# A change to a kernel

A Trainium2 kernel in raw Bass. Each change is traced through the code before it is run; then its result is given, and at the end why.

## The inputs

From the reference program:

~~~python
kernel_name = 'mk_decoder_postln_d2_seqx_r4_f53d2a'
~~~

The reference program's inputs, by name, type and shape:

~~~text
x: float32 [16, 128, 512]
ctx_2048: float32 [16, 128, 512]
pos_BxS2: int32 [16, 128]
itok_BxS_4096_4607: int32 [16, 128]
mask_BxS2_bk0: bool [16, 128]
L0_attn_A_log: float32 [512, 16]
L0_attn_x_proj_w: float32 [32, 512]
L0_attn_x_proj_b: float32 [32]
L0_attn_dt_proj_w: float32 [512, 512]
L0_attn_dt_proj_b: float32 [512]
L0_attn_out_proj_w: float32 [512, 512]
L0_attn_out_proj_b: float32 [512]
L0_xattn_Wq: float32 [2048, 512]
L0_xattn_Wk: float32 [512, 512]
L0_xattn_Wv: float32 [512, 512]
L0_xattn_Wo: float32 [512, 2048]
L0_xattn_q_norm_w: float32 [128]
L0_xattn_k_norm_w: float32 [128]
L0_ffn_W_g: float32 [2048, 512]
L0_ffn_W_u: float32 [2048, 512]
L0_ffn_W_d: float32 [512, 2048]
L1_attn_Wq: float32 [512, 512]
L1_attn_Wk: float32 [128, 512]
L1_attn_Wv: float32 [128, 512]
L1_attn_Wo: float32 [512, 512]
L1_xattn_norm_w: float32 [512]
L1_xattn_wq: float32 [512, 512]
L1_xattn_wk: float32 [512, 512]
L1_xattn_wv: float32 [512, 512]
L1_xattn_wo: float32 [512, 512]
L1_xattn_wg: float32 [512, 512]
L1_ffn_gate_w: float32 [64, 512]
L1_ffn_mask_up_w: float32 [8, 512, 8]
L1_ffn_gate_proj_w: float32 [8, 352, 512]
L1_ffn_up_proj_w: float32 [8, 352, 512]
L1_ffn_down_proj_w: float32 [8, 512, 352]
L1_ffn_inv_map: int32 [8, 8]
~~~

## The kernel

This version passes the check below. Parts that the changes do not touch are left out, as marked.

~~~python
import concourse.bass as bass
from concourse import mybir
from contextlib import ExitStack
F32 = mybir.dt.float32
BF16 = mybir.dt.bfloat16
I32 = mybir.dt.int32
U8 = mybir.dt.uint8
ALU = mybir.AluOpType
ACT = mybir.ActivationFunctionType
AX = mybir.AxisListType
P = 128
SEQS = 16
D = 512
KB = D // P
ROUND = 12582912.0
class Frame:
    def __init__(self, nc, stack):
# ... lines 18 to 23 left out
        self.X = self.sb("X", [P, SEQS, D], F32)
# ... lines 25 to 27 left out
    def sb(self, name, shape, dt, stack=None):
        return (stack or self.stack).enter_context(self.nc.sbuf_tensor(name, shape, dt))
# ... lines 30 to 40 left out
class Count:
    def __init__(self, frame, name, per=1):
        self.sem, self.per = frame.sem(name), per
    def at(self, s, n=None):
        return s * self.per + (self.per if n is None else n)
class WeightLoader:
    def __init__(self, fr, st, tag, width=2048, buffers=2):
        self.fr = fr
# ... lines 49 to 53 left out
    def add(self, dram, high, low, func=ACT.Copy):
# ... lines 55 to 58 left out
    def sync(self, sp, low_done, first=0, last=None):
# ... lines 60 to 64 left out
    def scalar(self, act, first=0, last=None):
# ... lines 66 to 68 left out
    def vector(self, eng, low_done, first=0, last=None):
# ... lines 70 to 91 left out
class LayerNorm:
    STEPS = 5
    def __init__(self, fr, st, tag, eps=1e-5):
        self.fr, self.eps = fr, eps
        self.r = fr.sb(f"{tag}_ln_r", [P, D], F32, st)
        self.stats = fr.sb(f"{tag}_ln_stats", [P, 6], F32, st)
        self.mv = fr.sb(f"{tag}_ln_mv", [P, 2], F32, st)
        self.ve = fr.sb(f"{tag}_ln_ve", [P, 1], F32, st)
        self.rstd = fr.sb(f"{tag}_ln_rstd", [P, 1], F32, st)
        self.steps = Count(fr, f"{tag}_ln_steps", self.STEPS)
        self.power = Count(fr, f"{tag}_ln_power")
        self.passed = fr.sem(f"{tag}_ln_passed")
    def vector(self, dve, s, branch, branch_free, factor=None):
        X, c = self.fr.X[:, s, :], self.steps
        if factor is None:
            dve.tensor_tensor(self.r[:, :], branch, X, ALU.add).then_inc(c.sem, 1)
        else:
            dve.scalar_tensor_tensor(self.r[:, :], branch, factor, X, ALU.mult, ALU.add).then_inc(c.sem, 1)
        dve.wait_ge(c.sem, c.at(s, 1))
        dve.sem_inc(branch_free, 1)
        self.statistics(dve, s)
    def statistics(self, dve, s):
        c = self.steps
        dve.wait_ge(c.sem, c.at(s, 1))
        dve.bn_stats(self.stats[:, :], self.r[:, :]).then_inc(c.sem, 1)
        dve.wait_ge(c.sem, c.at(s, 2))
        dve.sem_inc(self.passed, 1)
        dve.bn_aggr(self.mv[:, :], self.stats[:, :]).then_inc(c.sem, 1)
        dve.wait_ge(c.sem, c.at(s, 3))
        dve.tensor_scalar(self.ve[:, :], self.mv[:, 1:2], self.eps, None, ALU.add).then_inc(c.sem, 1)
    def vector_end(self, dve, s):
        dve.wait_ge(self.power.sem, self.power.at(s))
        dve.tensor_scalar(self.fr.X[:, s, :], self.r[:, :], self.mv[:, 0:1], self.rstd[:, 0:1],
                          ALU.subtract, ALU.mult).then_inc(self.steps.sem, 1)
        dve.wait_ge(self.steps.sem, self.steps.at(s, 5))
    def gpsimd(self, pool, s):
        pool.wait_ge(self.steps.sem, self.steps.at(s, 4))
        pool.tensor_tensor(self.rstd[:, :], self.ve[:, :], self.fr.neghalf[:, 0:1],
                           ALU.pow).then_inc(self.power.sem, 1)
class QuarterNorm:
    QS = SEQS // 4
    def __init__(self, fr, st, tag, eps=1e-5):
        self.fr, self.eps = fr, eps
        self.stats = fr.sb(f"{tag}_qn_stats", [P, self.QS, 6], F32, st)
        self.mv = fr.sb(f"{tag}_qn_mv", [P, self.QS, 2], F32, st)
        self.ve = fr.sb(f"{tag}_qn_ve", [P, self.QS], F32, st)
        self.rstd = fr.sb(f"{tag}_qn_rstd", [P, self.QS], F32, st)
        self.stat = Count(fr, f"{tag}_qn_stat", self.QS)
        self.aggr = Count(fr, f"{tag}_qn_aggr", 2)
        self.power = Count(fr, f"{tag}_qn_power")
        self.normed = Count(fr, f"{tag}_qn_normed", self.QS)
        self.passed = fr.sem(f"{tag}_qn_passed")
    def vector(self, dve, q):
        if q:
            dve.wait_ge(self.aggr.sem, self.aggr.at(q - 1))
        for s in range(self.QS):
            dve.bn_stats(self.stats[:, s, :], self.fr.X[:, self.QS * q + s, :]).then_inc(self.stat.sem, 1)
        if q:
            dve.wait_ge(self.normed.sem, self.normed.at(q - 1))
        dve.wait_ge(self.stat.sem, self.stat.at(q))
        dve.sem_inc(self.passed, 1)
        for s in range(self.QS):
            a = dve.bn_aggr(self.mv[:, s, :], self.stats[:, s, :])
        a.then_inc(self.aggr.sem, 1)
        dve.wait_ge(self.aggr.sem, self.aggr.at(q, 1))
        dve.tensor_scalar(self.ve[:, :], self.mv[:, :, 1], self.eps, None, ALU.add).then_inc(self.aggr.sem, 1)
    def gpsimd(self, pool, q):
        pool.wait_ge(self.aggr.sem, self.aggr.at(q))
        pool.tensor_tensor(self.rstd[:, :], self.ve[:, :], self.fr.neghalf[:, 0:self.QS], ALU.pow).then_inc(self.power.sem, 1)
    def vector_end(self, dve, q):
        dve.wait_ge(self.power.sem, self.power.at(q))
        for s in range(self.QS):
            X = self.fr.X[:, self.QS * q + s, :]
            dve.tensor_scalar(X, X, self.mv[:, s, 0:1], self.rstd[:, s:s + 1], ALU.subtract, ALU.mult).then_inc(self.normed.sem, 1)
class Quantizer:
    STEPS = 5
    def __init__(self, fr, st, tag, least=None):
        self.fr, self.least = fr, least
        self.amax = fr.sb(f"{tag}_q_amax", [P, 1], F32, st)
        self.s = fr.sb(f"{tag}_q_s", [P, 1], F32, st)
        self.r = fr.sb(f"{tag}_q_r", [P, 1], F32, st)
        self.t = fr.sb(f"{tag}_q_t", [P, D], F32, st)
        self.q = fr.sb(f"{tag}_q_int", [P, D], BF16, st)
        self.steps = Count(fr, f"{tag}_q_steps", 6)
        self.done = Count(fr, f"{tag}_q_done")
    def vector(self, dve, s, y, inverse):
        c = self.steps
        dve.tensor_reduce(self.amax[:, :], y, AX.X, ALU.max, apply_absolute_value=True).then_inc(c.sem, 1)
        dve.wait_ge(c.sem, c.at(s, 1))
        least = self.least if self.least is not None else 0.0
        dve.tensor_scalar(inverse, self.amax[:, :], least, 1.0 / 127.0, ALU.max, ALU.mult).then_inc(c.sem, 1)
        dve.wait_ge(c.sem, c.at(s, 2))
        dve.reciprocal(self.s[:, :], inverse).then_inc(c.sem, 1)
        dve.wait_ge(c.sem, c.at(s, 3))
        dve.tensor_scalar(self.t[:, :], y, self.s[:, 0:1], 127.0, ALU.mult, ALU.min).then_inc(c.sem, 1)
        dve.wait_ge(c.sem, c.at(s, 4))
        dve.tensor_scalar(self.t[:, :], self.t[:, :], -128.0, ROUND, ALU.max, ALU.add).then_inc(c.sem, 1)
    def scalar(self, act, s):
        act.wait_ge(self.steps.sem, self.steps.at(s, 5))
        act.activation(self.q[:, :], self.t[:, :], ACT.Copy, bias=-ROUND).then_inc(self.steps.sem, 1)
def stage_ffn(fr, w_g, w_u, w_d):
    nc = fr.nc
    H = w_g.shape[1] // KB
    CH = 4
    CW = H // CH
    with ExitStack() as st:
        sg = fr.sb("f_sg", [P, KB, H], BF16, st)
        su = fr.sb("f_su", [P, KB, H], BF16, st)
        sd = fr.sb("f_sd", [P, H // P, D], BF16, st)
        wl = WeightLoader(fr, st, "f", 2048, 4)
        wlow = fr.sem("f_wlow")
        wl.add(w_g, sg[:, :, :].rearrange("p k h -> p (k h)"), None, ACT.Sign)
        wl.add(w_u, su[:, :, :].rearrange("p k h -> p (k h)"), None, ACT.Sign)
        wl.add(w_d, sd[:, :, :].rearrange("p k h -> p (k h)"), None, ACT.Sign)
        nchunks = len(wl.chunks)
        ln = LayerNorm(fr, st, "f")
        qz = Quantizer(fr, st, "f")
        stats = fr.sb("f_stats", [P, 6], F32, st)
        mv = fr.sb("f_mv", [P, 2], F32, st)
        ve = fr.sb("f_ve", [P, 1], F32, st)
        rstd = fr.sb("f_rstd", [P, 1], F32, st)
        y = fr.sb("f_y", [P, D], F32, st)
        inv = fr.sb("f_inv", [P, 2], F32, st)
        new_inv = fr.sb("f_newinv", [P, 1], F32, st)
        qT = [fr.sb(f"f_qT{j}", [P, KB, P], BF16, st) for j in range(2)]
        silu = [fr.sb(f"f_silu{j}", [P, CW], F32, st) for j in range(2)]
        prod = [fr.sb(f"f_prod{j}", [P, CW], F32, st) for j in range(2)]
        pTh = [fr.sb(f"f_pTh{j}", [P, CW], BF16, st) for j in range(2)]
        pTl = [fr.sb(f"f_pTl{j}", [P, CW], BF16, st) for j in range(2)]
        ps_g = [fr.ps(f"f_psg{j}", [P, CW], F32, st) for j in range(2)]
        ps_u = [fr.ps(f"f_psu{j}", [P, CW], F32, st) for j in range(2)]
        ps_q = fr.ps("f_psq", [P, D], BF16, st)
        ps_t = [fr.ps(f"f_pst{j}", [P, CW], F32, st) for j in range(2)]
        ps_o = fr.ps("f_pso", [P, D], F32, st)
        inv_ready = Count(fr, "f_inv")
        pre = Count(fr, "f_pre", 4)
        pre_power = Count(fr, "f_prepow")
        q_turned = Count(fr, "f_qturned")
        qT_ready = Count(fr, "f_qTready")
        g_done = Count(fr, "f_gdone", CH)
        u_done = Count(fr, "f_udone", CH)
        silu_done = Count(fr, "f_silud", CH)
        prod_done = Count(fr, "f_prodd", CH)
        turned = Count(fr, "f_turned", CH)
        high = Count(fr, "f_high", CH)
        low = Count(fr, "f_low", CH)
        down = Count(fr, "f_down", CH)
        out_read = Count(fr, "f_outread")
        block = st.enter_context(nc.Block())
        @block.sync
        def _(sp):
            wl.sync(sp, wlow)
        @block.gpsimd
# ... lines 245 to 259 left out
        def _(dve):
# ... lines 261 to 293 left out
            def end(s):
                dve.wait_ge(down.sem, down.at(s))
                ln.vector(dve, s, ps_o[:, :], out_read.sem)
            def turn(s, p, first=False, last=False, last_x=False):
                for c in range(CH):
# ... lines 299 to 303 left out
                    if c == 1 and not first:
                        end(s - 1)
# ... lines 306 to 317 left out
            end(SEQS - 1)
# ... lines 319 to 355 left out
        def _(pe):
# ... lines 357 to 361 left out
            def up(s, c, p, first):
# ... lines 363 to 367 left out
                for w, ps, done in ((sg, ps_g[j], g_done), (su, ps_u[j], u_done)):
# ... lines 369 to 371 left out
                    mm.then_inc(done.sem, 1)
# ... lines 373 to 404 left out
def stage_moe(fr, w_router, w_groups, inv_map, expert_id, part_mask, out):
# ... lines 406 to 409 left out
    I = IB * P
    R = 3 * GE
    WCOLS = 2 * KB * I + IB * D + KB * R
# ... lines 413 to 415 left out
    with ExitStack() as st:
# ... lines 417 to 427 left out
        xs = [fr.sb(f"m_xs{j}", [P, D], F32, st) for j in range(2)]
# ... lines 429 to 452 left out
        def part(buf, kind):
            n, size = {"gate": (0, KB * I), "up": (KB * I, KB * I), "down": (2 * KB * I, IB * D),
                       "mover": (2 * KB * I + IB * D, KB * R)}[kind]
# ... lines 456 to 931 left out
def stage_xattn(fr, positions, freqs, norms, ctxT, wq, wk, wv, wo, tables):
# ... lines 933 to 936 left out
    with ExitStack() as st:
# ... lines 938 to 940 left out
        woh, wol = (fr.sb(f"a_wo{n}", [P, 16, D], BF16, st) for n in "hl")
# ... lines 942 to 948 left out
        xs = fr.sb("a_xs", [P, D], F32, st)
# ... lines 950 to 1170 left out
        def _(dve):
# ... lines 1172 to 1244 left out
            def end(s):
                dve.wait_ge(out_done.sem, out_done.at(s))
                ln.vector(dve, s, ps_o[:, :], out_read.sem)
            def turn(s, p, first=False, last=False, last_x=False):
                for g in range(4):
# ... lines 1250 to 1263 left out
                    if g == 1 and not first:
                        end(s - 1)
# ... lines 1266 to 1273 left out
            end(SEQS - 1)
# ... lines 1275 to 1389 left out
    turn(0, 0, first=True)
# ... lines 1391 to 1396 left out
class HeadCore:
    GH, HW = 4, 32
    def __init__(self, fr, st, tag, key_groups, scale):
        self.fr, self.KG, self.SCALE = fr, key_groups, scale
        sb, ps = fr.sb, fr.ps
# ... lines 1402 to 1414 left out
        self.o = sb(f"{tag}_o", [P, D], F32, st)
# ... lines 1416 to 1418 left out
        self.diag = Count(fr, f"{tag}_diag")
# ... lines 1420 to 1432 left out
    def clear(self, pool):
        for b in self.kdh + self.kdl:
            pool.memset(b[:, :, :, :], 0.0).then_inc(self.diag.sem, 1)
# ... lines 1436 to 1507 left out
def stage_bitattn(fr, w_q, w_k, w_v, w_o, rope, causal):
    nc = fr.nc
    NQ, NK = 512, 128
    with ExitStack() as st:
        ln = LayerNorm(fr, st, "b")
        core = HeadCore(fr, st, "b", 1, HeadCore.HW ** -0.5)
        quant = [Quantizer(fr, st, "b", 1e-5), Quantizer(fr, st, "bo", 1e-5)]
        qx, qo = quant
        W = fr.sb("b_w", [P, KB * (NQ + 2 * NK) + KB * D], F32, st)
        Wi = fr.sb("b_wi", [P, KB * (NQ + 2 * NK) + KB * D], BF16, st)
        sizes = [KB * NQ, KB * NK, KB * NK, KB * D]
        starts = [sum(sizes[:n]) for n in range(4)]
        wq, wk, wv, wo = (Wi[:, a:a + n].rearrange("p (k n) -> p k n", k=KB) for a, n in zip(starts, sizes))
        ones = fr.sb("b_ones", [P, P], F32, st)
# ... lines 1522 to 1586 left out
        def _(act):
# ... lines 1588 to 1596 left out
            def turned_high(n, j):
# ... lines 1598 to 1600 left out
                act.wait_ge(core.diag.sem, 4)
# ... lines 1602 to 1636 left out
        def _(dve):
# ... lines 1638 to 1642 left out
            step(dve.memset(ones[:, :], 1.0))
# ... lines 1644 to 1665 left out
            def rotate(k, j):
# ... lines 1667 to 1671 left out
                for src, m, r, heads, col, part, done, turned in (
# ... lines 1673 to 1681 left out
                    dve.scalar_tensor_tensor(rv[:, :, 16:32], sv[:, :, 0:16], sc[j][:, col:col + 1], tv[:, :, 16:32],
                                             ALU.mult, ALU.mult).then_inc(done.sem, 1)
# ... lines 1684 to 1703 left out
            def end(s):
                if late(s, 1):
                    dve.wait_ge(ln.steps.sem, ln.steps.at(s - 1))
                dve.tensor_scalar(osc[:, :], invo[:, :], sw[:, 3:4], None, ALU.mult).then_inc(oscaled.sem, 1)
                dve.wait_ge(oscaled.sem, oscaled.at(s))
                dve.wait_ge(out_done.sem, out_done.at(s))
                ln.vector(dve, s, ps_q[:, :], out_read.sem, osc[:, 0:1])
                ln.vector_end(dve, s)
            def turn(s, p, first=False, last=False, last_x=False):
                for g in range(4):
# ... lines 1714 to 1725 left out
                    if g == 3 and not first:
                        end(s - 1)
# ... lines 1728 to 1736 left out
            end(SEQS - 1)
        @block.tensor
        def _(pe):
# ... lines 1740 to 1773 left out
                pe.wait_ge(k_rot.sem, k_rot.at(n))
                pe.wait_ge(core.v_ready.sem, core.v_ready.at(n))
                pe.transpose(ps_k[:, 0:P], kr[:, :], fr.ident[:, :]).then_inc(k_turned.sem, 1)
            def turn_output(s):
                pe.wait_ge(qo.steps.sem, qo.steps.at(s))
                pe.wait_ge(xT_ready.sem, min(s + 3, SEQS) if isinstance(s, int) else xT_ready.at(s + 2))
                out = ps_x[:, 0:256].bitcast(BF16)
                for k in range(KB):
                    mm = pe.transpose(out[:, k * P:(k + 1) * P], qo.q[:, k * P:(k + 1) * P], fr.identb[:, :])
                mm.then_inc(o_turned.sem, 1)
            def branch(s):
                pe.wait_ge(oT_ready.sem, oT_ready.at(s))
                pe.wait_ge(q_mul.sem, min(s + 3, SEQS) if isinstance(s, int) else q_mul.at(s + 2))
                for k in range(KB):
                    mm = pe.matmul(ps_q[:, :], oT[:, k, :], wo[:, k, :], start=(k == 0), stop=(k == KB - 1))
                mm.then_inc(out_done.sem, 1)
            def causal_mask(out, j):
                pe.matmul(out, fr.identb[:, :], mask[:, :], start=True, stop=False)
            def turn(s, p, first=False, last=False, last_x=False):
                for g in range(4):
                    if g < 3 or not last:
                        core.scores(pe, *following(s, g, p), causal_mask)
                    core.turn_probs(pe, s, g)
                    if g:
                        core.values(pe, s, g - 1, p)
                    elif not first:
                        core.values(pe, s - 1, 3, 1 - p)
                    if g == 0 and not last:
                        project(s + 1, 1 - p)
                    if g == 1 and not first:
                        turn_output(s - 1)
                    if g == 2 and not last:
                        turn_rows(s + 1)
                    if g == 2 and not first:
                        branch(s - 1)
                    if g == 3 and not last_x:
                        turn_x(s + 2)
            pe.wait_ge(prep, 6)
            pe.matmul(ps_q[:, 0:4], ones[:, :], wsum[:, :], start=True, stop=True).then_inc(wtotal, 1)
            pe.wait_ge(wdone, 4)
            turn_x(0)
            turn_x(1)
            project(0, 0)
            turn_rows(0)
            core.scores(pe, 0, 0, 0, causal_mask)
            pipeline(turn, pe)
            core.values(pe, SEQS - 1, 3, 1)
            turn_output(SEQS - 1)
            branch(SEQS - 1)
def stage_memory(fr, ctxT, w_q, w_k, w_v, w_o, w_g, norm, mask_row, mask_col):
    nc = fr.nc
    EPS = 1e-6
    with ExitStack() as st:
        ln = LayerNorm(fr, st, "c")
        core = HeadCore(fr, st, "c", 4, 1.0)
        weights = {}
        wl = WeightLoader(fr, st, "c", 1024, 4)
        wlow = fr.sem("c_wlow")
        for n, src in (("k", w_k), ("v", w_v), ("q", w_q), ("g", w_g), ("o", w_o)):
            h, l = (fr.sb(f"c_w{n}{x}", [P, KB, D], BF16, st) for x in "hl")
            weights[n] = (h, l)
            wl.add(src, h[:, :, :].rearrange("p k n -> p (k n)"), l[:, :, :].rearrange("p k n -> p (k n)"))
        nchunks = len(wl.chunks)
        normw = fr.sb("c_norm", [P, D], F32, st)
        mrow_i = fr.sb("c_mrowi", [1, SEQS * P // 4], I32, st)
        mcol_i = fr.sb("c_mcoli", [P, SEQS // 4], I32, st)
        mrow = fr.sb("c_mrow", [1, SEQS, P], BF16, st)
        mcol = fr.sb("c_mcol", [P, SEQS], F32, st)
        one = fr.sb("c_one", [1, P], BF16, st)
        ones = fr.sb("c_ones", [P, D], F32, st)
        mcur = [fr.sb(f"c_mcur{j}", [1, 4, P], BF16, st) for j in range(2)]
        mv = [fr.sb(f"c_mv{j}", [P, 1], F32, st) for j in range(2)]
        cf = fr.sb("c_cf", [P, KB * P], F32, st)
        cTh = [fr.sb(f"c_cTh{j}", [P, KB * P], BF16, st) for j in range(2)]
        cTl = [fr.sb(f"c_cTl{j}", [P, KB * P], BF16, st) for j in range(2)]
        sq = fr.sb("c_sq", [P, D], F32, st)
        ssq = fr.sb("c_ssq", [P, 1], F32, st)
        sse = fr.sb("c_sse", [P, 1], F32, st)
        rstd = fr.sb("c_rstd", [P, 1], F32, st)
        xn = fr.sb("c_xn", [P, D], F32, st)
        nTh = [fr.sb(f"c_nTh{j}", [P, KB * P], BF16, st) for j in range(2)]
        nTl = [fr.sb(f"c_nTl{j}", [P, KB * P], BF16, st) for j in range(2)]
        krow = fr.sb("c_krow", [P, D], F32, st)
        qrow = fr.sb("c_qrow", [P, D], F32, st)
        gate = [fr.sb(f"c_gate{j}", [P, D], F32, st) for j in range(2)]
        gated = fr.sb("c_gated", [P, D], F32, st)
        oTh = fr.sb("c_oTh", [P, KB * P], BF16, st)
        oTl = fr.sb("c_oTl", [P, KB * P], BF16, st)
        ps_p = [fr.ps(f"c_psp{j}", [P, 512], F32, st) for j in range(2)]
        ps_x = fr.ps("c_psx", [P, 512], F32, st)
        loaded = fr.sem("c_loaded")
        masks = fr.sem("c_masks")
        ctx_loaded = Count(fr, "c_ctxloaded", 16)
        mcur_ready = Count(fr, "c_mcur", 2)
        c_high = Count(fr, "c_chigh")
        c_low = Count(fr, "c_clow")
        squared = Count(fr, "c_squared")
        mean_e = Count(fr, "c_meane")
        power = Count(fr, "c_power")
        xn_ready = Count(fr, "c_xn")
        n_turned = Count(fr, "c_nturned")
        n_high = Count(fr, "c_nhigh")
        n_low = Count(fr, "c_nlow")
        proj = Count(fr, "c_proj", 4)
        k_row = Count(fr, "c_krow")
        v_high = Count(fr, "c_vhigh")
        q_row = Count(fr, "c_qrow")
        g_tanh = Count(fr, "c_gexp")
        k_turned = Count(fr, "c_kturned")
        k_high = Count(fr, "c_khigh")
        q_turned = Count(fr, "c_qturned")
        q_high = Count(fr, "c_qhigh")
        g_plus = Count(fr, "c_gplus")
        g_ready = Count(fr, "c_gready")
        o_turned = Count(fr, "c_oturned")
        o_high = Count(fr, "c_ohigh")
        o_low = Count(fr, "c_olow")
        out_done = Count(fr, "c_out")
        out_gated = Count(fr, "c_outgated")
        out_free = Count(fr, "c_outfree")
        block = st.enter_context(nc.Block())
        @block.sync
        def _(sp):
            for dst, src in ((mrow_i[:, :], mask_row), (mcol_i[:, :], mask_col), (normw[:, :], norm)):
                sp.dma_start(dst, src).then_inc(loaded, 16)
            wl.sync(sp, wlow)
            def context(s):
                if late(s, 1):
                    sp.wait_ge(c_high.sem, c_high.at(s - 1))
                    sp.wait_ge(c_low.sem, c_low.at(s - 1))
                sp.dma_start(cf[:, :], ctxT[s]).then_inc(ctx_loaded.sem, 16)
            context(0)
            with sp.Fori(1, SEQS) as s:
                context(s)
        @block.gpsimd
        def _(pool):
            core.clear(pool)
            pool.memset(one[:, :], 1.0).then_inc(core.diag.sem, 1)
            pool.memset(ones[:, :], 1.0).then_inc(core.diag.sem, 1)
            pool.wait_ge(core.diag.sem, 6)
            def context_low(n, j):
                pool.wait_ge(c_high.sem, c_high.at(n))
                pool.tensor_tensor(cTl[j][:, :], cf[:, :], cTh[j][:, :], ALU.subtract).then_inc(c_low.sem, 1)
            def mask(n, j):
                if late(n, 2):
                    pool.wait_ge(core.scored.sem, core.scored.at(n - 2))
                    pool.wait_ge(core.v_ready.sem, core.v_ready.at(n - 2))
                pool.tensor_copy(mcur[j][:, :, :], mrow[:, bass.ds(n, 1), :].broadcast_to([1, 4, P])).then_inc(mcur_ready.sem, 1)
                pool.tensor_copy(mv[j][:, :], mcol[:, bass.ds(n, 1)]).then_inc(mcur_ready.sem, 1)
            def norm_power(n):
                pool.wait_ge(mean_e.sem, mean_e.at(n))
                pool.tensor_tensor(rstd[:, :], sse[:, :], fr.neghalf[:, 0:1], ALU.pow).then_inc(power.sem, 1)
            def turn(s, p, first=False, last=False, last_x=False):
                if not last_x:
                    context_low(s + 2, p)
                    norm_power(s + 2)
                if not first:
                    ln.gpsimd(pool, s - 1)
                if not last_x:
                    mask(s + 2, p)
            pool.wait_ge(masks, 5)
            for n in range(2):
                mask(n, n)
                context_low(n, n)
                norm_power(n)
            pipeline(turn, pool)
            ln.gpsimd(pool, SEQS - 1)
        @block.scalar
        def _(act):
            wl.scalar(act)
            def context_high(n, j):
                act.wait_ge(ctx_loaded.sem, ctx_loaded.at(n))
                if late(n, 2):
                    act.wait_ge(proj.sem, proj.at(n - 2))
                act.activation(cTh[j][:, :], cf[:, :], ACT.Copy).then_inc(c_high.sem, 1)
            def squares(n):
                if late(n, 1):
                    act.wait_ge(mean_e.sem, mean_e.at(n - 1))
                    act.wait_ge(squared.sem, squared.at(n - 1))
                act.activation(sq[:, :], fr.X[:, n, :], ACT.Square, accum_out=ssq[:, :]).then_inc(squared.sem, 1)
            def high(dst, src, before, at, done):
                act.wait_ge(before.sem, before.at(at))
                act.activation(dst, src, ACT.Copy).then_inc(done.sem, 1)
            def values(n, j):
                act.wait_ge(proj.sem, proj.at(n, 2))
                act.wait_ge(mcur_ready.sem, mcur_ready.at(n))
                act.activation(core.vh[j][:, :], ps_p[1][:, :], ACT.Copy, scale=mv[j][:, 0:1]).then_inc(v_high.sem, 1)
            def keys(n, j):
                act.wait_ge(proj.sem, proj.at(n, 1))
                if late(n, 1):
                    act.wait_ge(k_turned.sem, k_turned.at(n - 1))
                act.activation(krow[:, :], ps_p[0][:, :], ACT.Copy).then_inc(k_row.sem, 1)
                values(n, j)
            def queries(n, j):
                act.wait_ge(proj.sem, proj.at(n, 3))
                if late(n, 1):
                    act.wait_ge(q_turned.sem, q_turned.at(n - 1))
                act.activation(qrow[:, :], ps_p[0][:, :], ACT.Copy, scale=HeadCore.HW ** -0.5).then_inc(q_row.sem, 1)
            def gates(n, j):
                act.wait_ge(proj.sem, proj.at(n, 4))
                if late(n, 2):
                    act.wait_ge(out_gated.sem, out_gated.at(n - 2))
                act.activation(gate[j][:, :], ps_p[1][:, :], ACT.Tanh, scale=0.5).then_inc(g_tanh.sem, 1)
            def keys_high(n, j):
                act.wait_ge(k_turned.sem, k_turned.at(n))
                act.wait_ge(core.diag.sem, 5)
                for h in range(4):
                    rows = slice(32 * h, 32 * h + 32)
                    a = act.activation(core.kdh[j][rows, :, h, :], ps_x[rows, :].rearrange("p (c t) -> p c t", c=4), ACT.Copy)
                a.then_inc(k_high.sem, 1)
            def turn(s, p, first=False, last=False, last_x=False):
                for g in range(4):
                    core.high_part(act, s, g)
                    if g < 3 or not last:
                        core.exponentials(act, *following(s, g, p))
                    if g == 0:
                        if not last:
                            keys(s + 1, 1 - p)
                        if not last_x:
                            squares(s + 2)
                            context_high(s + 2, p)
                        if not first:
                            high(oTh[:, :], ps_x[:, :], o_turned, s - 1, o_high)
                    if g == 1 and not last:
                        keys_high(s + 1, 1 - p)
                        queries(s + 1, 1 - p)
                    if g == 2 and not last:
                        high(core.qTh[1 - p][:, :, :].rearrange("p g t -> p (g t)"), ps_x[:, :], q_turned, s + 1, q_high)
                        gates(s + 1, 1 - p)
                    if g == 3 and not last_x:
                        high(nTh[p][:, :], ps_x[:, :], n_turned, s + 2, n_high)
            for n in range(2):
                context_high(n, n)
                squares(n)
            for n in range(2):
                high(nTh[n][:, :], ps_x[:, :], n_turned, n, n_high)
            keys(0, 0)
            queries(0, 0)
            gates(0, 0)
            keys_high(0, 0)
            high(core.qTh[0][:, :, :].rearrange("p g t -> p (g t)"), ps_x[:, :], q_turned, 0, q_high)
            core.exponentials(act, 0, 0, 0)
            pipeline(turn, act)
            high(oTh[:, :], ps_x[:, :], o_turned, SEQS - 1, o_high)
        @block.vector
        def _(dve):
            dve.wait_ge(loaded, 48)
            dve.tensor_copy(mcol[:, :], mcol_i[:, :].bitcast(U8)).then_inc(masks, 1)
            dve.tensor_scalar(mrow[:, :, :].rearrange("p s t -> p (s t)"), mrow_i[:, :].bitcast(U8), 1e30, -1e30, ALU.mult, ALU.add).then_inc(masks, 4)
            wl.vector(dve, wlow)
            def norm_mean(n):
                dve.wait_ge(squared.sem, squared.at(n))
                if late(n, 1):
                    dve.wait_ge(power.sem, power.at(n - 1))
                dve.tensor_scalar(sse[:, :], ssq[:, :], 1.0 / D, EPS, ALU.mult, ALU.add).then_inc(mean_e.sem, 1)
            def norm_apply(n):
                dve.wait_ge(power.sem, power.at(n))
                if late(n, 1):
                    dve.wait_ge(n_turned.sem, n_turned.at(n - 1))
                dve.scalar_tensor_tensor(xn[:, :], fr.X[:, n, :], rstd[:, 0:1], normw[:, :], ALU.mult, ALU.mult).then_inc(xn_ready.sem, 1)
            def low(dst, src, high, before, at, done):
                dve.wait_ge(before.sem, before.at(at))
                dve.tensor_tensor(dst, src, high, ALU.subtract).then_inc(done.sem, 1)
            def values(n, j):
                dve.wait_ge(v_high.sem, v_high.at(n))
                dve.scalar_tensor_tensor(core.vl[j][:, :], ps_p[1][:, :], mv[j][:, 0:1], core.vh[j][:, :],
                                         ALU.mult, ALU.subtract).then_inc(core.v_ready.sem, 1)
            def keys_low(n, j):
                dve.wait_ge(k_high.sem, k_high.at(n))
                for h in range(4):
                    rows = slice(32 * h, 32 * h + 32)
                    a = dve.tensor_tensor(core.kdl[j][rows, :, h, :], ps_x[rows, :].rearrange("p (c t) -> p c t", c=4),
                                          core.kdh[j][rows, :, h, :], ALU.subtract)
                a.then_inc(core.k_ready.sem, 1)
            def gate_branch(s, p):
                dve.wait_ge(out_done.sem, out_done.at(s))
                if late(s, 1):
                    dve.wait_ge(out_free.sem, out_free.at(s - 1))
                dve.wait_ge(g_tanh.sem, g_tanh.at(s))
                dve.scalar_tensor_tensor(gated[:, :], gate[p][:, :], 1.0, ps_p[0][:, :], ALU.add, ALU.mult).then_inc(out_gated.sem, 1)
            def end(s):
                dve.wait_ge(out_gated.sem, out_gated.at(s))
                ln.vector(dve, s, gated[:, :], out_free.sem, 0.5)
                ln.vector_end(dve, s)
            def turn(s, p, first=False, last=False, last_x=False):
                for g in range(4):
                    if g < 3 or not last:
                        core.maxima(dve, *following(s, g, p)[:2])
                    if g == 0:
                        if not first:
                            core.divide(dve, s - 1, 1 - p)
                        if not last:
                            values(s + 1, 1 - p)
                        if not last_x:
                            norm_mean(s + 2)
                        if not first:
                            low(oTl[:, :], ps_x[:, :], oTh[:, :], o_high, s - 1, o_low)
                    if g == 1 and not last:
                        keys_low(s + 1, 1 - p)
                    if g == 1 and not first:
                        gate_branch(s - 1, 1 - p)
                    if g == 1:
                        core.low_part(dve, s, g)
                    if g == 1 and not first:
                        end(s - 1)
                    if g == 2 and not last:
                        low(core.qTl[1 - p][:, :, :].rearrange("p g t -> p (g t)"), ps_x[:, :],
                            core.qTh[1 - p][:, :, :].rearrange("p g t -> p (g t)"), q_high, s + 1, core.q_ready)
                    if g == 2 and not last_x:
                        norm_apply(s + 2)
                    if g == 3 and not last_x:
                        low(nTl[p][:, :], ps_x[:, :], nTh[p][:, :], n_high, s + 2, n_low)
                    if g != 1:
                        core.low_part(dve, s, g)
            for n in range(2):
                norm_mean(n)
                norm_apply(n)
            for n in range(2):
                low(nTl[n][:, :], ps_x[:, :], nTh[n][:, :], n_high, n, n_low)
            values(0, 0)
            keys_low(0, 0)
            low(core.qTl[0][:, :, :].rearrange("p g t -> p (g t)"), ps_x[:, :],
                core.qTh[0][:, :, :].rearrange("p g t -> p (g t)"), q_high, 0, core.q_ready)
            core.maxima(dve, 0, 0)
            pipeline(turn, dve)
            core.divide(dve, SEQS - 1, 1)
            low(oTl[:, :], ps_x[:, :], oTh[:, :], o_high, SEQS - 1, o_low)
            gate_branch(SEQS - 1, 1)
            end(SEQS - 1)
        @block.tensor
        def _(pe):
            def product(out, a, w, done):
                for k in range(KB):
                    cols = slice(k * P, (k + 1) * P)
                    mm = three(pe, out, (a[0][:, cols], a[1][:, cols]), (w[0][:, k, :], w[1][:, k, :]), k == 0, k == KB - 1)
                mm.then_inc(done.sem, 1)
            def turn_rows(rows, done):
                for k in range(KB):
                    mm = pe.transpose(ps_x[:, k * P:(k + 1) * P], rows[:, k * P:(k + 1) * P], fr.ident[:, :])
                mm.then_inc(done.sem, 1)
            def keys(n, j):
                pe.wait_ge(c_low.sem, c_low.at(n))
                if late(n, 1):
                    pe.wait_ge(g_tanh.sem, g_tanh.at(n - 1))
                product(ps_p[0][:, :], (cTh[j], cTl[j]), weights["k"], proj)
            def values(n, j):
                product(ps_p[1][:, :], (cTh[j], cTl[j]), weights["v"], proj)
            def queries(n, j):
                pe.wait_ge(n_low.sem, n_low.at(n))
                if late(n, 2):
                    pe.wait_ge(out_gated.sem, out_gated.at(n - 2))
                pe.wait_ge(k_row.sem, k_row.at(n))
                product(ps_p[0][:, :], (nTh[j], nTl[j]), weights["q"], proj)
            def gates(n, j):
                pe.wait_ge(core.v_ready.sem, core.v_ready.at(n))
                product(ps_p[1][:, :], (nTh[j], nTl[j]), weights["g"], proj)
            def turn_keys(n):
                pe.wait_ge(k_row.sem, k_row.at(n))
                if late(n, 2):
                    pe.wait_ge(o_low.sem, o_low.at(n - 2))
                else:
                    pe.wait_ge(n_low.sem, n_low.at(1))
                turn_rows(krow, k_turned)
            def turn_queries(n):
                pe.wait_ge(q_row.sem, q_row.at(n))
                pe.wait_ge(core.k_ready.sem, core.k_ready.at(n))
                turn_rows(qrow, q_turned)
            def turn_norm(n):
                pe.wait_ge(xn_ready.sem, xn_ready.at(n))
                if late(n, 2):
                    pe.wait_ge(core.q_ready.sem, core.q_ready.at(n - 1))
                elif n == 1:
                    pe.wait_ge(n_low.sem, n_low.at(0))
                turn_rows(xn, n_turned)
            def turn_output(s):
                pe.wait_ge(core.o_ready.sem, core.o_ready.at(s))
                pe.wait_ge(n_low.sem, min(s + 3, SEQS) if isinstance(s, int) else n_low.at(s + 2))
                turn_rows(core.o, o_turned)
            def branch(s):
                pe.wait_ge(o_low.sem, o_low.at(s))
                pe.wait_ge(k_row.sem, min(s + 3, SEQS) if isinstance(s, int) else k_row.at(s + 2))
                pe.wait_ge(q_row.sem, min(s + 2, SEQS) if isinstance(s, int) else q_row.at(s + 1))
                product(ps_p[0][:, :], (oTh, oTl), weights["o"], out_done)
            def mask(out, j):
                pe.matmul(out, one[:, :], mcur[j][:, :, :].rearrange("p h t -> p (h t)"), start=True, stop=False)
            def turn(s, p, first=False, last=False, last_x=False):
                for g in range(4):
                    if g < 3 or not last:
                        core.scores(pe, *following(s, g, p), mask)
                    core.turn_probs(pe, s, g)
                    if g == 0 and not last:
                        keys(s + 1, 1 - p)
                    if g == 1 and not last:
                        turn_keys(s + 1)
                    if g == 1 and not first:
                        branch(s - 1)
                    if g == 2 and not last:
                        turn_queries(s + 1)
                    if g == 3 and not last_x:
                        turn_norm(s + 2)
                    if g:
                        core.values(pe, s, g - 1, p)
                    elif not first:
                        core.values(pe, s - 1, 3, 1 - p)
                    if g == 0 and not last:
                        values(s + 1, 1 - p)
                    if g == 0 and not first:
                        turn_output(s - 1)
                    if g == 1 and not last:
                        queries(s + 1, 1 - p)
                    if g == 2 and not last:
                        gates(s + 1, 1 - p)
            pe.wait_ge(wl.high_done, nchunks)
            pe.wait_ge(wlow, nchunks)
            pe.wait_ge(core.diag.sem, 6)
            pe.wait_ge(mcur_ready.sem, 4)
            turn_norm(0)
            turn_norm(1)
            keys(0, 0)
            values(0, 0)
            queries(0, 0)
            gates(0, 0)
            turn_keys(0)
            turn_queries(0)
            core.scores(pe, 0, 0, 0, mask)
            pipeline(turn, pe)
            core.values(pe, SEQS - 1, 3, 1)
            turn_output(SEQS - 1)
            branch(SEQS - 1)
def stage_ssm(fr, x_in, xT, w_dt, b_dt, w_x, b_x, w_out, b_out, a_log, bc_dram):
    nc = fr.nc
    N = a_log.shape[1] // KB
    TQ, QS = 4, 4
    TW = QS * P
    WS = 4
    with ExitStack() as st:
        wl = WeightLoader(fr, st, "s", 1024)
        wlow = fr.sem("s_wlow")
        wdt = [fr.sb(f"s_wdt{x}", [P, KB, D], BF16, st) for x in "hl"]
        wx = [fr.sb(f"s_wx{x}", [P, KB, 2 * N], BF16, st) for x in "hl"]
        wout = [fr.sb(f"s_wout{x}", [P, KB, D], BF16, st) for x in "hl"]
        for src, (h, l) in ((w_dt, wdt), (w_x, wx), (w_out, wout)):
            wl.add(src, h[:, :, :].rearrange("p k n -> p (k n)"), l[:, :, :].rearrange("p k n -> p (k n)"))
        nchunks = len(wl.chunks)
        bdt = fr.sb("s_bdt", [P, KB], F32, st)
        bx = fr.sb("s_bx", [2 * N, 1], F32, st)
        bout = fr.sb("s_bout", [P, D], F32, st)
        nega = fr.sb("s_nega", [P, KB, N], F32, st)
        xf = [fr.sb(f"s_xf{j}", [P, KB, TW], F32, st) for j in range(2)]
        xh = fr.sb("s_xh", [P, KB, TW], BF16, st)
        xl = fr.sb("s_xl", [P, KB, TW], BF16, st)
        bc = fr.sb("s_bc", [2 * N, TW], F32, st)
        dt = [fr.sb(f"s_dt{j}", [P, KB, TW], F32, st) for j in range(2)]
        u = [fr.sb(f"s_u{j}", [P, KB, TW], F32, st) for j in range(2)]
        soft = fr.sb("s_soft", [P, KB, TW], F32, st)
        decay = [fr.sb(f"s_decay{j}", [P, KB, TW], F32, st) for j in range(2)]
        state = [fr.sb(f"s_state{j}", [P, KB, TW], F32, st) for j in range(WS)]
        bt = [fr.sb(f"s_bt{j}", [P, TW], F32, st) for j in range(2)]
        ct = [fr.sb(f"s_ct{j}", [P, TW], F32, st) for j in range(2)]
        yh = fr.sb("s_yh", [P, KB, TW], BF16, st)
        yl = fr.sb("s_yl", [P, KB, TW], BF16, st)
        ln = QuarterNorm(fr, st, "s")
        ps_y = [fr.ps(f"s_psy{m}", [P, TW], F32, st) for m in range(KB)]
        ps_f = [fr.ps(f"s_psf{j}", [P, TW], F32, st) for j in range(2)]
        ps_o = [fr.ps(f"s_pso{j}", [P, D], F32, st) for j in range(2)]
        loaded = fr.sem("s_loaded")
        rows_loaded = fr.sem("s_rows")
        exp_a = fr.sem("s_expa")
        cleared = fr.sem("s_cleared")
        x_loaded = Count(fr, "s_xloaded", 16)
        x_high = Count(fr, "s_xhigh")
        x_low = Count(fr, "s_xlow")
        bc_done = Count(fr, "s_bcdone")
        bc_ready = Count(fr, "s_bcready")
        bc_stored = Count(fr, "s_bcstored", 16)
        dt_done = Count(fr, "s_dtdone", KB)
        soft_step = Count(fr, "s_softstep", 2 * KB + 2)
        dt_ready = Count(fr, "s_dtready")
        u_ready = Count(fr, "s_uready")
        b_loaded = [fr.sem(f"s_bloaded{j}") for j in range(2)]
        c_loaded = [fr.sem(f"s_cloaded{j}") for j in range(2)]
        decayed = Count(fr, "s_decayed")
        driven = Count(fr, "s_driven")
        scanned = Count(fr, "s_scanned")
# ... lines 2258 to 2531 left out
def layout(inputs):
# ... lines 2533 to 2565 left out
    out["me_norm"] = np.ascontiguousarray(np.broadcast_to(i["L1_xattn_norm_w"], (P, D)))
# ... lines 2567 to 2569 left out
    xt = blocks(i["x"].reshape(-1, D)).reshape(P, KB, 4, -1)
# ... lines 2571 to 2576 left out
    out["ss_bout"] = np.ascontiguousarray(np.broadcast_to(i["L0_attn_out_proj_b"], (P, D)))
    out["ss_alog"] = blocks(i["L0_attn_A_log"].T)
    out["moe_router"] = blocks(i["L1_ffn_gate_w"])
    G, I = i["L1_ffn_gate_proj_w"].shape[:2]
    IP = 3 * P
    groups = []
    for g in range(G):
        gate, up = np.zeros((2, IP, D), np.float32)
        gate[:I], up[:I] = i["L1_ffn_gate_proj_w"][g], i["L1_ffn_up_proj_w"][g]
        down = np.zeros((D, IP), np.float32)
# ... lines 2587 to 2603 left out
OUT_SHAPE = (SEQS, P, D)
# ... lines 2605 to 2611 left out
        fr = Frame(nc, stack)
# ... lines 2613 to 2631 left out
~~~

## The check

Each version is built for the chip and then run in the instruction-level simulator with its race detector on. The run must end, and the outputs must be finite and agree with the reference within bounds. A version can fail by a data race, a semaphore race, a deadlock, NaN or inf, wrong values, a read of memory that it has not written, or a refusal by the build. The simulator fills memory that was never written with NaN and refuses most reads of bytes that still belong to an earlier tile.

## Change 1, to the kernel above

~~~diff
--- before.py
+++ after.py
@@ -2081,6 +2081,8 @@
                             core.qTh[1 - p][:, :, :].rearrange("p g t -> p (g t)"), q_high, s + 1, core.q_ready)
                     if g == 2 and not last_x:
                         norm_apply(s + 2)
+                    if g == 2 and not first:
+                        end(s - 1)
                     if g == 3 and not last_x:
                         low(nTl[p][:, :], ps_x[:, :], nTh[p][:, :], n_high, s + 2, n_low)
                     if g != 1:
~~~

### Trace

1. The diff has one hunk, in `stage_memory`, inside the vector engine's `turn`. After `norm_apply(s + 2)` at g == 2 it adds `if g == 2 and not first: end(s - 1)`. The call touches `gated`, `ln.r`, `ln.stats`, `ln.mv`, `ln.ve`, `ln.rstd`, row s - 1 of `fr.X`, and the semaphores `out_gated`, `out_free`, `ln.steps`, `ln.passed` and `ln.power`. No buffer, bank or shape is new.

2. Is this the only `end` of a turn? No. `if g == 1 and not first: end(s - 1)` is still printed above it. So turn 1 runs `end(0)` at g == 1 and again at g == 2, and the last turn does the same with `end(14)`. `end(15)` after the pipeline runs once.

3. First `end(0)`, in turn 1. `ln.steps` has per = 5 and starts at 0. `scalar_tensor_tensor` into `r` brings it to 1, and `wait_ge(c.sem, c.at(0, 1))` waits for 1. `sem_inc(branch_free, 1)` takes `out_free` to 1. `bn_stats` gives 2, waited. `bn_aggr` gives 3, waited. The `ve` write gives 4. Pool's `ln.gpsimd(pool, 0)` waits for 4, writes `rstd`, and `power` becomes 1. `vector_end` waits for power 1, writes X row 0, gives 5 and waits for `at(0, 5)` = 5. Everything is ordered here.

4. Second `end(0)`, same turn, g == 2. Is its entry ordered? `out_gated` >= 1 is already met, and `gated` is next written only by `gate_branch(1)` in turn 2. The old readers of `r` and the old write of X row 0 were closed by the wait for 5. The entry is legal. The `norm_apply(3)` just before it reads X row 3 and writes `xn`, which is disjoint.

5. Do the inner waits still order the steps? The second `scalar_tensor_tensor` writes `r` and will move `steps` from 5 to 6. The wait after it is again `c.at(0, 1)` = 1, and `statistics` repeats that wait for 1. Both pass with the semaphore at 5, before the write has finished. `dve.bn_stats(self.stats[:, :], self.r[:, :])` then reads `r` with nothing ordering it behind the write. The Trainium skill's VectorE page says the DRAIN does not make a same-engine read-after-write safe and that a semaphore is needed; the intervening items are only waits and `sem_inc`, which the sequencer handles. Nothing closes this access.

6. The same holds down the chain. The wait for 2 before `bn_aggr` reads `stats`, and the wait for 3 before `ve` is computed from `mv`, are both met by the old 5. `power.at(0)` = 1 is also already met, so `vector_end` reads `r` and `mv` without a wait for their new writes.

7. Across engines: after the second pass, the `steps` values are 6, 7, 8, 9 and 10. Pool's `ln.gpsimd(pool, 1)` waits for `at(1, 4)` = 9, which is now met by the second `end(0)`'s `ve` write. Pool may write `rstd` while the second `vector_end` for row 0 reads `self.rstd[:, 0:1]`. Pool may still be held by its own earlier waits, so this one depends on the schedule.

8. Middle trip, `end(7)` in turn 8: seven doubled calls have already added 70, while `at(7, 1)` is 36. All its waits on `steps` are stale even on the first call. `out_free` stands at 14 where `gate_branch(8)` would ask for 8, so the guard on overwriting `gated` is loose too.

9. Could it hang? Every added item is an increment or a wait on a count already reached, and all waits are `wait_ge`. Surplus counts only release waits early. No cycle appears.

10. Values: row 0 becomes LayerNorm of (0.5 * gated + the already normalised row), with `rstd` from the first pass. The output would be wrong even with perfect order, but that shows only in a comparison at the end. The values stay finite, as `r` and the statistics were all written once before.

11. Ranking: the unordered `bn_stats` read of `r` in the second `end(0)` comes first and depends on no other engine. The `rstd` overlap follows, and wrong values come last. With the race detector on, the forecast is a report of a data race on `c_ln_r` in turn 1.

Verdict before the run: it fails with a data race (chance of passing: 1 in 100).

### Result

The version failed with a data race.

~~~text
RaceCondition: Single-core race (core 0)
READ(c_ln_r) without proper synchronization with prior op WRITE(c_ln_r) which is DVE instruction #2803, but this READ is only synchronized with DVE instructions through #2800.
Prior Instruction I-12099 : DVE TensorScalarPtr wait:S[c_outgated]>=R[DVE_tmp_11994] out=[dt.float32@c_ln_r_set:[[512, 128], [1, 512]]] in=[dt.float32@c_gated_set:[[512, 128], [1, 512]], 0.5, dt.float32@X_set:R[DVE_tmp_12055][[8192, 128], [1, 512]]] op0=AluOpType.mult reverse0=False op1=AluOpType.add reverse1=False apply_transpose=False is_tensor_scalar_addr=False is_scalar_tensor_tensor=True is_tensor_tensor_scan=False negate_second_output=False  update:S[c_ln_steps]++1
Current Instruction I-12103 : DVE BNStats wait:S[c_ln_steps]>=R[DVE_tmp_12059] out=[dt.float32@c_ln_stats_set:[[6, 128], [1, 6]]] in=[dt.float32@c_ln_r_set:[[512, 128], [1, 512]]]  update:S[c_ln_steps]++1
~~~

## Trying a fix

Steps 2 and 5 found it: I-12103, the second call's `bn_stats`, reads `c_ln_r` behind I-12099, write #2803, while synchronised only through #2800. The repair needs one `end(s - 1)` per turn. The old call at g == 1 goes; the added one at g == 2 stays.

~~~diff
--- before.py
+++ after.py
@@ -2075,6 +2075,4 @@
                     if g == 1:
                         core.low_part(dve, s, g)
-                    if g == 1 and not first:
-                        end(s - 1)
                     if g == 2 and not last:
                         low(core.qTl[1 - p][:, :, :].rearrange("p g t -> p (g t)"), ps_x[:, :],
~~~

Each row now adds five to `ln.steps` and one to `out_free`, so `at(s, 1)` to `at(s, 5)` count the current writes again. `gate_branch(s - 1)` still precedes `end(s - 1)`, and the next one follows it. Pool needs only `norm_mean(s + 2)` from g == 0 before serving `power`, so no cycle appears. The later call touches row s - 1, not row s + 2. The remaining risk is an order that left-out `HeadCore` code drew from the old place, which is small. Chance of passing: 94 in 100.

The patched version passed the check.

The run confirms that one `end(s - 1)` per turn at g == 2 passes; it was not run on a chip. The patch cures the fault, keeps the added line and gives up only the old g == 1 call. The forecast's "Pool needs only `norm_mean(s + 2)`" is too narrow: `context_low(s + 2)` waits for `c_high`, and `ln.gpsimd(pool, s - 1)` for step 4 of `ln.steps`. No printed place repeats the slip.

## Why change 1 failed

The deciding rule is `Count.at` in the code: five increments per row fit one pass per row, and a wait below the count already reached orders nothing behind a write whose increment is still to come. Before the change, the single call at g == 1 made each wait equal the count of its own producer. On a chip the pair stays open, by the VectorE rule that step 5 cites; apart from timing, row s - 1 would be normalised twice, so values would be wrong (not run).

The trace in hindsight. The forecast was right, and step 5 decided it. Step 3's counts to 5 and step 7's 9 recount correctly. Step 8's 70 and 36 hold, but "`out_free` stands at 14 where `gate_branch(8)` would ask for 8" is false: `gate_branch(8)` runs in turn 9, after both `end(7)` calls, when it is 16; at 14, in turn 8, `gate_branch(7)` asks for 7. The guard is loose either way.

The result settles the `r` pair. Step 7 is wrong that Pool may write `rstd` during the second `vector_end` for row 0. In turn 2 Pool runs `norm_power(4)` before `ln.gpsimd(pool, 1)`, and its `mean_e` wait needs `norm_mean(4)`, which the in-order vector queue issues after that `vector_end`. The early release itself is real: Pool can then pass its wait for 9 before `end(1)` writes `ve`. That effect and the wrong values of step 10 are not shown by the message; the patched version, with one call per row, has neither.

To carry over. When a change calls a helper again for the same index and its waits are computed from that index, recount the semaphore at the second call: waits already met no longer order its writes before its reads.
